# Transformer block with near and far attention, experts and feed-forward

A Trainium2 kernel in raw Bass, and a series of changes to it. Each change is traced through the code, then its result is given.

The kernel runs one block over 2048 tokens with five engines that are ordered only by explicit semaphores. A 32-step main loop pairs one attention head group of a 256-token chunk (`c = i // 4`, `h = i % 4`) with one expert of a 512-token quarter (`q = i // 8`, `e = i % 8`). The Tensor engine fills PSUM banks 0 to 7 with scores, projections and mixing products; Activation and Vector evacuate them; Activation applies `Exp` and `Tanh`; Vector takes maxima, sums and transposes and forms the expert products. Pool computes far-attention scores and outputs, which the sync engine routes through DRAM into `ofar_tok`. Most step buffers have two slots chosen by `i % 2` or `q % 2`, and a counting semaphore guards each reuse of a slot or bank.

## The inputs

The reference program's inputs, by name, type and shape:

~~~text
L0_attn_x: float32 [1, 2048, 128]
L0_attn_ln1_g: float32 [128]
L0_attn_ln1_b: float32 [128]
L0_attn_qkv_w: float32 [128, 384]
L0_attn_qkv_b: float32 [384]
L0_attn_gate_w: float32 [128, 128]
L0_attn_gate_b: float32 [128]
L0_attn_out_w: float32 [128, 128]
L0_attn_out_b: float32 [128]
L0_attn_pos_bias: float32 [38, 16]
L0_attn_ln2_g: float32 [128]
L0_attn_ln2_b: float32 [128]
L0_attn_fc1_w: float32 [128, 512]
L0_attn_fc1_b: float32 [512]
L0_attn_fc2_w: float32 [512, 128]
L0_attn_fc2_b: float32 [128]
L0_ffn_router_weight: float32 [8, 128]
L0_ffn_router_bias: float32 [8]
L0_ffn_gate_up_proj: float32 [8, 128, 256]
L0_ffn_gate_up_bias: float32 [8, 256]
L0_ffn_down_proj: float32 [8, 128, 128]
L0_ffn_down_bias: float32 [8, 128]
~~~

## The kernel

This version passes the check below. Parts that the changes do not touch are left out, as marked.

~~~python
import concourse.bass as bass
from concourse import mybir
from contextlib import ExitStack
TOKENS, D = 2048, 128
TILES = TOKENS // 128
QUARTERS, QT = 4, 4
HEADS, HD = 16, 8
HG = HEADS // 4
WINDOW = 64
FF, EXPERTS, INNER = 512, 8, 128
FC = FF // 128
EPS = 1e-5
CLOSED = -1e30
FAR = (48, 64, 96, 128, 192)
NFAR = len(FAR)
LIMIT, ALPHA = 7.0, 1.702
STEPS = 32
C_G1, C_B1, C_G2, C_B2, C_BQ, C_BK, C_GU, C_F1 = 0, 1, 2, 3, 4, 5, 6, 22
N_COLS = C_F1 + FC
R_QKV, R_GATE, R_ROUTER, R_OUT, R_FC2 = 0, 384, 512, 520, 648
N_ROW = 776
def shifted_pieces(n, first_tile):
# ... lines 23 to 29 left out
def build(nc, x, ident, anti, headmask, before, onehot, cols, row, far_bias, band, w_tok, w_qk_router,
          gate_up, down, down_bias, fc1, fc2, out_w, out):
    fp32, fp32r = mybir.dt.float32, mybir.dt.float32r
    ALU, ACT, AX = mybir.AluOpType, mybir.ActivationFunctionType, mybir.AxisListType
    qkv_dram = nc.dram_tensor("qkv_scratch", (128, 4, 3, TILES, 32), fp32, kind="Internal").ap()
    far_dram = nc.dram_tensor("far_scratch", (QUARTERS, 4, 4, 32, QT * 36), fp32, kind="Internal").ap()
    with ExitStack() as ctx:
        def sb(name, shape, dt=fp32):
            return ctx.enter_context(nc.sbuf_tensor(name, shape, dt))
        def sem(name):
            return ctx.enter_context(nc.semaphore(name))
# ... lines 41 to 113 left out
        bank = [ctx.enter_context(nc.psum_tensor(f"bank{i}", [128, 512], fp32)) for i in range(8)]
# ... lines 115 to 131 left out
        S = {n: sem(n) for n in names}
        SPLITS = ([(wtok_hi, wtok_lo, 0, 512), (wqk_hi, wqk_lo, 0, 264)]
                  + [(gu_hi, gu_lo, 512 * i, 512) for i in range(4)] + [(fc1_hi, fc1_lo, 0, 512)])
        SPLIT_SRC = [w_tok, w_qk_router] + [gate_up[:, 512 * i:512 * i + 512] for i in range(4)] + [fc1]
        N_GU = 3
# ... lines 137 to 139 left out
        FAR_SHIFT = (0, 2, 3, 4, 6)
        N_SMALL = 16 * 14
        N_MAT = 16 * 4
        with nc.Block() as block:
            @block.sync
            def _(sp):
# ... lines 146 to 150 left out
                sp.dma_start(cols_sb[:], cols).then_inc(small_in, 16)
                sp.dma_start(row_sb[:], row.to_broadcast([128, N_ROW])).then_inc(small_in, 16)
                for s in range(2):
                    n = SPLITS[s][3]
                    sp.dma_start(stage[:, s, 0:n], SPLIT_SRC[s]).then_inc(stage_in[s], 16)
                sp.dma_start(headmask_sb[:], headmask).then_inc(small_in, 16)
                sp.dma_start(anti_raw, anti).then_inc(small_in, 16)
                sp.dma_start(before_sb[:], before.to_broadcast([128, EXPERTS * EXPERTS])).then_inc(small_in, 16)
                sp.dma_start(onehot_raw[:], onehot).then_inc(small_in, 16)
                for j in range(4):
# ... lines 161 to 167 left out
                for s in range(2, 4):
                    sp.wait_ge(S["split_done"], s - 1)
                    sp.dma_start(stage[:, s % 2, :], SPLIT_SRC[s]).then_inc(stage_in[s % 2], 16)
                def keys48(q):
                    for j in range(4):
                        for half in range(2):
                            n, r0, rs0 = (1, 16, 0) if half else (2, 0, 16)
                            for g0, g1, s0, back, skip in shifted_pieces(n, QT * q):
                                for w in (1, 2):
                                    dst = kv48[32 * j + r0:32 * j + r0 + 16, q % 2, w - 1, :, :].rearrange(
                                        "p (g t) x -> p g t x", g=4)[:, g0:g1, skip:QT, :]
                                    src = by_g[s0:s0 + g1 - g0, rs0:rs0 + 16, j, w,
                                               QT * q - back + skip:QT * q - back + QT, :]
                                    sp.dma_start(dst, src.rearrange("g r t x -> r g t x")).then_inc(k48_in[q], 16)
                for q in range(QUARTERS):
# ... lines 183 to 190 left out
                            dst = (hg_kv[32 * j:32 * j + 32, w - 1, :, QT * q:QT * q + QT, :] if w else
                                   hg_q[32 * j:32 * j + 32, q % 2, :, :].rearrange("p (g t) x -> p g t x", g=4))
                            sp.dma_start(dst,
                                         by_g[:, :, j, w, QT * q:QT * q + QT, :].rearrange("g r t x -> r g t x")
                                         ).then_inc(hg_in[q], 16)
                    if q == 0:
                        sp.wait_ge(S["zeroed"], 1)
                    if q < 2:
                        keys48(q)
                    if q == 0:
                        for s in range(4, len(SPLITS)):
                            sp.wait_ge(S["split_done"], s - 1)
                            sp.dma_start(stage[:, s % 2, :], SPLIT_SRC[s]).then_inc(stage_in[s % 2], 16)
                for q in range(QUARTERS):
                    sp.wait_ge(S["ofar_done"], q + 1)
                    if q + 2 < QUARTERS:
                        keys48(q + 2)
                    sp.wait_ge(S["inv_done"], q + 1)
                    for j in range(4):
                        sp.dma_start(far_dram[q, j].rearrange("g r n -> r g n"),
                                     ofar[32 * j:32 * j + 32, q % 2, :, :].rearrange("p (g t) x -> p g (t x)", g=4)
                                     ).then_inc(far_out[q], 16)
                    sp.wait_ge(far_out[q], 64)
                    if q >= 1:
                        sp.wait_ge(S["mix2"], q)
                    sp.dma_start(ofar_tok[:].rearrange("p j t x -> p j (t x)"),
                                 far_dram[q].rearrange("j g r n -> (g r) j n")).then_inc(far_in[q], 16)
                ov = out.rearrange("(t p) c -> p t c", p=128)
                for q in range(QUARTERS):
                    sp.wait_ge(S["y_done"], q + 1)
                    sp.dma_start(ov[:, QT * q:QT * q + QT, :], x_sb[:, QT * q:QT * q + QT, :]).then_inc(stored, 16)
                sp.wait_ge(stored, 16 * QUARTERS)
            def k48_total(q):
                return 16 * sum(4 * 2 * len(shifted_pieces(n, QT * q)) for n in (1, 2))
            @block.gpsimd
            def _(pool):
                P = nc.gpsimd
                chain = [0]
                def link(ins):
                    chain[0] += 1
                    ins.then_inc(S["pool_chain"], 1)
                    pool.wait_ge(S["pool_chain"], chain[0])
# ... lines 233 to 238 left out
                def split(s):
# ... lines 240 to 248 left out
                    P.tensor_tensor(flat2(lo)[:, at:at + n], raw, flat2(hi)[:, at:at + n].bitcast(fp32),
                                    ALU.subtract).then_inc(S["split_done"], 1)
                split(0)
                split(1)
# ... lines 253 to 268 left out
                def far_scores(q):
# ... lines 270 to 275 left out
                    for f, n in enumerate(FAR_SHIFT):
# ... lines 277 to 280 left out
                        else:
                            for g0, g1, s0, back, skip in shifted_pieces(n, QT * q):
# ... lines 283 to 285 left out
                                last = P.tensor_tensor(pv[:, g0:g1, skip:QT, :],
                                                       qv[:, g0:g1, skip:QT, :],
                                                       hg_kv[:, 0, s0:s0 + g1 - g0, t0 + skip:t0 + QT, :], ALU.mult)
                        link(last)
                        p8 = prod[:].rearrange("p (n d) -> p n d", d=HD)
                        t4 = tree[:].rearrange("p (n d) -> p n d", d=4)
                        link(P.tensor_tensor(t4, p8[:, :, 0:4], p8[:, :, 4:8], ALU.add))
                        link(P.tensor_tensor(t4[:, :, 0:2], t4[:, :, 0:2], t4[:, :, 2:4], ALU.add))
                        link(P.tensor_tensor(sfar[:, q % 2, f, :], t4[:, :, 0], t4[:, :, 1], ALU.add))
                        s3 = sfar[:, q % 2, f, :].rearrange("p (s h) -> p s h", h=HG)
                        last = P.tensor_tensor(s3, s3, far_bias_sb[:, f, :].unsqueeze(1).to_broadcast(
                            [128, 4 * QT, HG]), ALU.add)
                        if q == 0:
                            link(last)
                            s4 = sfar[:, 0, f, :].rearrange("p (g t h) -> p g t h", g=4, t=QT)
                            if f == 0:
                                link(P.memset(s4[:, 0, 0, :], CLOSED))
                                for j in range(4):
                                    last = P.memset(s4[32 * j:32 * j + 16, 1, 0, :], CLOSED)
                                    link(last)
                            else:
                                full, part = n // 4, n % 4
                                if full:
                                    last = P.memset(s4[:, :, 0:full, :], CLOSED)
                                if part:
                                    last = P.memset(s4[:, 0:part, full, :], CLOSED)
                    last.then_inc(S["sfar_done"], 1)
                def far_output(q):
                    pool.wait_ge(S["mall_done"], 8 * q + 8)
                    P.tensor_tensor(sfar[:, q % 2, :, :], sfar[:, q % 2, :, :],
                                    mall[:, q % 2].rearrange("p g t h -> p (g t h)").unsqueeze(1).to_broadcast(
                                        [128, NFAR, 4 * QT * HG]), ALU.subtract).then_inc(S["far_sh"], 1)
                    pool.wait_ge(S["far_exp"], q + 1)
                    if q >= 2:
                        pool.wait_ge(far_out[q - 2], 64)
                    ov = ofar[:, q % 2, :, 0:32].rearrange("p (g t) x -> p g t x", g=4)
                    pv = prod[:].rearrange("p (g t x) -> p g t x", g=4, t=QT)
                    for f, n in enumerate(FAR_SHIFT):
                        pf = sfar[:, q % 2, f, :].rearrange("p (g n) -> p g n", g=4)
                        if f == 0:
                            a = pf.unsqueeze(3).to_broadcast([128, 4, QT * HG, HD])
                            b = kv48[:, q % 2, 1, :, :].rearrange("p (g t) (h d) -> p g (t h) d", g=4, d=HD)
                            o = ofar[:, q % 2, :, 0:32].rearrange("p s (h d) -> p s h d", d=HD)
                            link(P.tensor_tensor(
                                o, sfar[:, q % 2, 0, :].rearrange("p (s h) -> p s h", h=HG).unsqueeze(3).to_broadcast(
                                    [128, 4 * QT, HG, HD]),
                                kv48[:, q % 2, 1, :, :].rearrange("p s (h d) -> p s h d", d=HD), ALU.mult))
                            continue
                        pieces = [p for p in shifted_pieces(n, QT * q) if p[4] < QT]
                        for g0, g1, s0, back, skip in pieces:
                            t0 = QT * q - back
                            last = P.tensor_tensor(
                                pv[:, g0:g1, skip:QT, :].rearrange("p g t (h d) -> p g (t h) d", d=HD),
                                pf[:, g0:g1, skip * HG:].unsqueeze(3).to_broadcast(
                                    [128, g1 - g0, (QT - skip) * HG, HD]),
                                hg_kv[:, 1, s0:s0 + g1 - g0, t0 + skip:t0 + QT, :].rearrange(
                                    "p g t (h d) -> p g (t h) d", d=HD), ALU.mult)
                        link(last)
                        for g0, g1, s0, back, skip in pieces:
                            last = P.tensor_tensor(ov[:, g0:g1, skip:QT, :], ov[:, g0:g1, skip:QT, :],
                                                   pv[:, g0:g1, skip:QT, :], ALU.add)
                        if f < NFAR - 1:
                            link(last)
                        else:
                            last.then_inc(S["ofar_done"], 1)
# ... lines 351 to 354 left out
                P.tensor_tensor(x_sb[:], x_sb[:], row_sb[:, R_FC2:R_FC2 + D].unsqueeze(1).to_broadcast(
                    [128, TILES, D]), ALU.add).then_inc(S["bias_added"], 1)
                P.tensor_scalar(gate[:], gate[:], 0.5, 0.5, ALU.mult, ALU.add).then_inc(S["gate_done"], 1)
                far_scores(1)
                split(len(SPLITS) - 1)
# ... lines 360 to 371 left out
            def _(act):
                A = nc.scalar
                def col(c):
                    return cols_sb[:, c:c + 1]
                act.wait_ge(S["aggr_done"], 1)
                A.activation(sd[:, 0, :], mv[:, :, 1], ACT.Sqrt, bias=EPS).then_inc(S["sd_done"], 1)
                act.wait_ge(S["dve_chain"], 3)
                A.activation(sd[:, 1, :], rs[:, 1, :], ACT.Sqrt, bias=EPS).then_inc(S["sd_done"], 1)
                for q in range(QUARTERS):
                    ts = slice(512 * q, 512 * q + 512)
# ... lines 382 to 389 left out
                    act.wait_ge(S["qk_ps"], 2 * q + 1)
                    A.activation(qt[:, ts], bank[2][:], ACT.Identity, bias=col(C_BQ)).then_inc(S["qt_done"], 1)
                    act.wait_ge(S["qk_ps"], 2 * q + 2)
                    A.activation(kt[:, 32 + 512 * q:32 + 512 * q + 512], bank[3][:], ACT.Identity,
                                 bias=col(C_BK)).then_inc(S["kt_done"], 1)
                act.wait_ge(S["logit_sh"], 1)
                A.activation(logit[:], logit[:], ACT.Exp).then_inc(S["logit_exp"], 1)
                for q in range(QUARTERS):
                    act.wait_ge(S["gate_pre"], QT * q + QT)
                    t = slice(QT * q, QT * q + QT)
                    A.activation(gate[:, t, :], gate[:, t, :], ACT.Tanh, scale=0.5).then_inc(S["gate_tanh"], 1)
                act.wait_ge(small_in, N_SMALL)
                act.wait_ge(S["zeroed"], 1)
# ... lines 403 to 410 left out
                def v_blocks(q):
                    act.wait_ge(hg_in[q], 16 * 12)
                    if q >= 2:
                        act.wait_ge(S["o_pv"], 8 * (q - 1) + 4)
                    for j in range(4):
                        last = A.copy(vbd[32 * j:32 * j + 32, q % 2, :, :, j].rearrange("p (g t) x -> p g (t x)", g=4),
                                      hg_kv[32 * j:32 * j + 32, 1, :, QT * q:QT * q + QT, :].rearrange(
                                          "p g t x -> p g (t x)"))
                    last.then_inc(S["vbd_done"], 1)
                def near_out(c):
                    act.wait_ge(S["o_pv"], 4 * c + 4)
                    if c == 0:
                        act.wait_ge(qkv_out[QUARTERS - 1], 16)
                    if c >= 4 and c % 2 == 0:
                        act.wait_ge(S["o_tr"], c // 2 - 1)
                    A.copy(onear[:, (c // 2) % 2, 256 * (c % 2):256 * (c % 2) + 256], bank[2][:, 0:256]
                           ).then_inc(S["o_done"], 1)
                def far_weights(q):
                    act.wait_ge(S["far_sh"], q + 1)
                    A.activation(sfar[:, q % 2, :, :], sfar[:, q % 2, :, :], ACT.Exp).then_inc(S["far_exp"], 1)
                def mix_evac(q):
                    act.wait_ge(S["mix_tr"], q + 1)
                    A.copy(mix_t, bank[7][:]).then_inc(S["mixt_done"], 1)
                v_blocks(0)
                for i in range(STEPS + 1):
                    if i < STEPS:
                        act.wait_ge(S["shifted"], i + 1)
                        A.activation(prob[:, i % 2, :, :], prob[:, i % 2, :, :], ACT.Exp).then_inc(S["near_exp"], 1)
                    if i >= 1:
                        act.wait_ge(S["g_half"], i)
                        A.activation(th_act[:, (i - 1) % 2, :], g_act[:, (i - 1) % 2, :], ACT.Tanh, scale=ALPHA
                                     ).then_inc(S["g_tanh"], 1)
                    if i < STEPS:
                        e = i % EXPERTS
                        act.wait_ge(S["gate_ps"], i + 1)
                        if i >= 2:
                            act.wait_ge(S["glu_done"], i - 1)
                        A.activation(g_act[:, i % 2, :], bank[3][:], ACT.Identity,
                                     bias=col(C_GU + 2 * e)).then_inc(S["g_raw"], 1)
                        act.wait_ge(S["up_ps"], i + 1)
                        if i >= 2:
                            act.wait_ge(S["down_ps"], i - 1)
                        A.activation(u_act[:, i % 2, :], bank[4][:], ACT.Identity,
                                     bias=up_bias1[:, e:e + 1]).then_inc(S["u_raw"], 1)
                    if i % 4 == 1 and i > 4:
                        near_out(i // 4 - 1)
                    if i % 8 == 1 and i > 8:
                        far_weights(i // 8 - 1)
                    if i % 8 == 5 and i // 8 < QUARTERS - 1:
                        v_blocks(i // 8 + 1)
                    if i % 8 == 7 and i > 8:
                        mix_evac(i // 8 - 1)
                near_out(7)
                far_weights(3)
                mix_evac(3)
                act.wait_ge(S["stats2"], 1)
                A.activation(sd[:, 0, :], mv[:, :, 1], ACT.Sqrt, bias=EPS).then_inc(S["sd_done"], 1)
                for q in range(QUARTERS):
                    act.wait_ge(S["h2_aff"], q + 1)
                    A.copy(xt_hi[:, 512 * q:512 * q + 512], xf[:, q % 2, :]).then_inc(S["h2_hi"], 1)
                    for f in range(FC):
                        act.wait_ge(S["fc1_ps"], FC * q + f + 1)
                        if q >= 2 and f == 0:
                            act.wait_ge(S["fc2_ps"], q - 1)
                        A.activation(hid[:, q % 2, f, :], bank[2 + f][:], ACT.Gelu,
                                     bias=col(C_F1 + f)).then_inc(S["hid_done"], 1)
            @block.vector
            def _(dve):
                V = nc.vector
                chain = [0]
                def link(ins):
                    chain[0] += 1
                    ins.then_inc(S["dve_chain"], 1)
                    dve.wait_ge(S["dve_chain"], chain[0])
                def col(c):
                    return cols_sb[:, c:c + 1]
                for t in range(TILES):
# ... lines 488 to 511 left out
                def operands(q):
# ... lines 513 to 524 left out
                    V.tensor_tensor(xn_lo[:, q % 2, :], xf[:, q % 2, :], xn_hi[:, q % 2, :].bitcast(fp32),
                                    ALU.subtract).then_inc(S["h_lo"], 1)
                def tokens(q):
                    if q == 0:
# ... lines 529 to 550 left out
                V.tensor_tensor(logit[:], logit[:], logit_m[:, 0, :].unsqueeze(2).to_broadcast(
                    [128, TILES, EXPERTS]), ALU.subtract).then_inc(S["logit_sh"], 1)
                dve.wait_ge(S["logit_exp"], 1)
                dve.wait_ge(S["consts_done"], 1)
# ... lines 555 to 582 left out
                def masked_q(c):
                    dve.wait_ge(S["qt_done"], c // 2 + 1)
                    if c >= 2:
                        dve.wait_ge(S["score_ps"], 4 * (c - 1))
                    for j in range(4):
                        last = V.tensor_scalar(qm[:, c % 2, j, :], qt[:, 256 * c:256 * c + 256],
                                               headmask_sb[:, j:j + 1], None, ALU.mult)
                    last.then_inc(S["qm_done"], 1)
                def far_max(q):
                    dve.wait_ge(S["sfar_done"], q + 1)
                    V.tensor_reduce(mfar[:, q % 2].rearrange("p g t h -> p (g t h)"),
                                    sfar[:, q % 2, :, :].rearrange("p f n -> p n f"), AX.X, ALU.max
                                    ).then_inc(S["mfar_done"], 1)
                def sums_and_transpose(i):
                    c, h = i // 4, i % 4
                    q, tl = c // 2, 2 * (c % 2)
                    dve.wait_ge(S["near_exp"], i + 1)
                    if i >= 2:
                        dve.wait_ge(S["o_pv"], i - 1)
                    V.tensor_reduce(lsum[:, q % 2, :, tl:tl + 2, h].rearrange("p g t -> p t g"),
                                    prob[:, i % 2].rearrange("p (t g) w -> p t g w", t=2), AX.X, ALU.add
                                    ).then_inc(S["sum_done"], 1)
                    V.transpose(prob_t[:, i % 2].rearrange("p s w -> p (s w)"),
                                prob[:, i % 2].rearrange("p s w -> p (s w)")).then_inc(S["probt_done"], 1)
                def expert_out(i):
                    dve.wait_ge(S["g_tanh"], i + 1)
                    V.scalar_tensor_tensor(out=th_act[:, i % 2, :], in0=th_act[:, i % 2, :], scalar=1.0,
                                           in1=g_act[:, i % 2, :], op0=ALU.add, op1=ALU.mult).then_inc(S["glu_done"], 1)
                    dve.wait_ge(S["glu_done"], i + 1)
                    V.tensor_tensor(u_act[:, i % 2, :], th_act[:, i % 2, :], u_act[:, i % 2, :], ALU.mult
                                    ).then_inc(S["gu_done"], 1)
                    dve.wait_ge(S["gu_done"], i + 1)
                    dve.wait_ge(S["wrep_ps"], i + 1)
                    V.tensor_tensor(u_act[:, i % 2, :], u_act[:, i % 2, :], bank[5][:], ALU.mult
                                    ).then_inc(S["act_done"], 1)
                def acc_out(q):
                    dve.wait_ge(S["down_ps"], EXPERTS * (q + 1))
                    t = slice(QT * q, QT * q + QT)
                    if q == 0:
                        dve.wait_ge(S["bias_added"], 1)
                    V.tensor_tensor(x_sb[:, t, :], x_sb[:, t, :], bank[6][:].rearrange("p (t c) -> p t c", c=D),
                                    ALU.add).then_inc(S["acc_done"], 1)
                def far_sum(q):
                    dve.wait_ge(S["far_exp"], q + 1)
                    if q >= 2:
                        dve.wait_ge(far_out[q - 2], 64)
                    dve.wait_ge(S["sum_done"], 8 * q + 8)
                    link(V.tensor_reduce(lfar[:, q % 2, :], sfar[:, q % 2, :, :].rearrange("p f n -> p n f"),
                                         AX.X, ALU.add))
                    link(V.tensor_tensor(lfar[:, q % 2, :], lfar[:, q % 2, :],
                                         lsum[:, q % 2].rearrange("p g t h -> p (g t h)"), ALU.add))
                    if q == 0:
                        dve.wait_ge(S["zeroed"], 1)
                    V.reciprocal(ofar[:, q % 2, :, 32:36], lfar[:, q % 2, :].rearrange("p (s h) -> p s h", h=HG)
                                 ).then_inc(S["inv_done"], 1)
                def mix_heads(q):
                    t = slice(QT * q, QT * q + QT)
                    dve.wait_ge(far_in[q], 16)
                    dve.wait_ge(S["o_tr"], q + 1)
                    if q >= 1:
                        dve.wait_ge(S["mix_tr"], q)
                    if q == 0:
                        dve.wait_ge(S["gate_done"], 1)
                    V.tensor_tensor(mix, bank[7][:].rearrange("p (t x j) -> p t x j", t=QT, j=4),
                                    ofar_tok[:, :, :, 0:32].rearrange("p j t x -> p t x j"), ALU.add
                                    ).then_inc(S["mix1"], 1)
                    dve.wait_ge(S["mix1"], q + 1)
                    for tt in range(QT):
                        last = V.tensor_tensor(
                            mix[:, tt].rearrange("p (h d) j -> p h d j", d=HD),
                            mix[:, tt].rearrange("p (h d) j -> p h d j", d=HD),
                            ofar_tok[:, :, tt, 32:36].rearrange("p j h -> p h j").unsqueeze(2).to_broadcast(
                                [128, HG, HD, 4]), ALU.mult)
                    last.then_inc(S["mix2"], 1)
                    dve.wait_ge(S["mix2"], q + 1)
                    V.tensor_tensor(mix.rearrange("p t x j -> p t (x j)"), mix.rearrange("p t x j -> p t (x j)"),
                                    gate[:, t, :], ALU.mult).then_inc(S["mix_done"], 1)
                def residual(q):
                    t = slice(QT * q, QT * q + QT)
                    dve.wait_ge(S["attn_ps"], q + 1)
                    V.tensor_tensor(xn0[:, t, :], xn0[:, t, :], bank[7][:].rearrange("p (t c) -> p t c", c=D),
                                    ALU.add).then_inc(S["x1_done"], 1)
                    dve.wait_ge(S["x1_done"], q + 1)
                    for tt in range(QT * q, QT * q + QT):
                        last = V.bn_stats(stats[:, tt, :], xn0[:, tt, :])
                    last.then_inc(S["stats_done"], 1)
                def clips(i):
                    dve.wait_ge(S["g_raw"], i + 1)
                    V.tensor_scalar(g_act[:, i % 2, :], g_act[:, i % 2, :], LIMIT, 0.5, ALU.min, ALU.mult
                                    ).then_inc(S["g_half"], 1)
                    dve.wait_ge(S["u_raw"], i + 1)
                    V.tensor_scalar(u_act[:, i % 2, :], u_act[:, i % 2, :], 1.0 - LIMIT, 1.0 + LIMIT, ALU.max, ALU.min
                                    ).then_inc(S["u_clip"], 1)
                masked_q(0)
                far_max(0)
                for i in range(STEPS):
                    c, h = i // 4, i % 4
                    q, tl = c // 2, 2 * (c % 2)
                    dve.wait_ge(S["score_ps"], i + 1)
                    V.tensor_reduce(mnear[:, i % 2, :], bank[i % 2][:].rearrange("p (s w) -> p s w", w=WINDOW),
                                    AX.X, ALU.max).then_inc(S["near_max"], 1)
                    dve.wait_ge(S["near_max"], i + 1)
                    if i % 8 == 0:
                        dve.wait_ge(S["mfar_done"], q + 1)
                        if q >= 2:
                            dve.wait_ge(S["far_sh"], q - 1)
                    mv_ = mall[:, q % 2, :, tl:tl + 2, h].rearrange("p g t -> p t g")
                    V.tensor_tensor(mv_, mnear[:, i % 2, :].rearrange("p (t g) -> p t g", t=2),
                                    mfar[:, q % 2, :, tl:tl + 2, h].rearrange("p g t -> p t g"), ALU.max
                                    ).then_inc(S["mall_done"], 1)
                    dve.wait_ge(S["mall_done"], i + 1)
                    if i >= 2:
                        dve.wait_ge(S["probt_done"], i - 1)
                    V.tensor_tensor(prob[:, i % 2].rearrange("p (t g) w -> p t g w", t=2),
                                    bank[i % 2][:].rearrange("p (t g w) -> p t g w", t=2, w=WINDOW),
                                    mv_.unsqueeze(3).to_broadcast([128, 2, 4, WINDOW]), ALU.subtract
                                    ).then_inc(S["shifted"], 1)
                    if i >= 1:
                        clips(i - 1)
                        sums_and_transpose(i - 1)
                        expert_out(i - 1)
                    if h == 1 and c + 1 < 8:
                        masked_q(c + 1)
                    if i % 8 == 1 and i > 8:
                        acc_out(q - 1)
                    if i % 8 == 2 and i > 8:
                        far_sum(q - 1)
                    if i % 8 == 5 and q + 1 < QUARTERS:
                        far_max(q + 1)
                    if i % 8 == 6 and q >= 1:
                        mix_heads(q - 1)
                    if i % 8 == 1 and q >= 2:
                        residual(q - 2)
                clips(STEPS - 1)
                sums_and_transpose(STEPS - 1)
                expert_out(STEPS - 1)
                acc_out(3)
                residual(2)
                far_sum(3)
                mix_heads(3)
                residual(3)
                dve.wait_ge(S["stats_done"], 1 + QUARTERS)
                for t in range(TILES):
                    last = V.bn_aggr(mv[:, t, :], stats[:, t, :])
                last.then_inc(S["stats2"], 1)
                dve.wait_ge(S["sd_done"], 3)
                link(V.reciprocal(rs[:, 0, :], sd[:, 0, :]))
                for q in range(QUARTERS):
                    for t in range(QT * q, QT * q + QT):
                        last = V.tensor_scalar(gate[:, t, :], xn0[:, t, :], mv[:, t, 0:1], rs[:, 0, t:t + 1],
                                               ALU.subtract, ALU.mult)
                    last.then_inc(S["normed"], 1)
                def ffn_operands(q):
                    ts = slice(512 * q, 512 * q + 512)
                    dve.wait_ge(S["h2_tr"], q + 1)
                    if q >= 2:
                        dve.wait_ge(S["h2_lo"], q - 1)
                    V.tensor_scalar(xf[:, q % 2, :], bank[q % 2][:], col(C_G2), col(C_B2), ALU.mult, ALU.add
                                    ).then_inc(S["h2_aff"], 1)
                    dve.wait_ge(S["h2_hi"], q + 1)
                    V.tensor_tensor(xt_lo[:, ts], xf[:, q % 2, :], xt_hi[:, ts].bitcast(fp32), ALU.subtract
                                    ).then_inc(S["h2_lo"], 1)
                def ffn_out(q):
# ... lines 746 to 756 left out
            def _(pe):
                E = nc.tensor
# ... lines 759 to 805 left out
                for q in range(QUARTERS):
# ... lines 807 to 812 left out
                    last.then_inc(S["w_tr"], 1)
                def scores(i):
                    c, h = i // 4, i % 4
                    b = bank[i % 2]
                    if h == 0:
                        pe.wait_ge(S["qm_done"], c + 1)
                        pe.wait_ge(S["kt_done"], c // 2 + 1)
                    if i == 0:
                        pe.wait_ge(S["consts_done"], 1)
                        pe.wait_ge(S["x_lo"], QUARTERS)
                        pe.wait_ge(S["xf_done"], QUARTERS)
                        pe.wait_ge(S["zeroed"], 1)
                    if i >= 2:
                        pe.wait_ge(S["shifted"], i - 1)
                    n0 = 0
                    if c == 0:
                        E.matmul(b[:, 0:WINDOW], anti_sb[:], band0_hi[:, h, :], start=True, stop=False,
                                 skip_group_check=True)
                        E.matmul(b[:, 32:WINDOW], anti_sb[:], band_lo[:, h, 32:], start=False, stop=False,
                                 skip_group_check=True)
                        n0 = 1
                    n = 8 - n0
                    for k, part in enumerate((band_hi, band_lo)):
                        E.matmul(b[:, WINDOW * n0:512].rearrange("p (s w) -> p s w", w=WINDOW), anti_sb[:],
                                 part[:, h, :].unsqueeze(1).to_broadcast([128, n, WINDOW]),
                                 start=(k == 0 and n0 == 0), stop=False, skip_group_check=True)
                    for s in range(8):
                        for j in range(4):
                            last = E.matmul(b[32 * j:32 * j + 32, WINDOW * s:WINDOW * s + WINDOW],
                                            qm[32 * h:32 * h + 32, c % 2, j, 32 * s:32 * s + 32],
                                            kt[32 * h:32 * h + 32, 256 * c + 32 * s:256 * c + 32 * s + WINDOW],
                                            start=False, stop=True, skip_group_check=True,
                                            tile_position=(32 * h, 32 * j))
                    last.then_inc(S["score_ps"], 1)
                def weighted_v(i):
                    c, h = i // 4, i % 4
                    if h == 0:
                        pe.wait_ge(S["vbd_done"], c // 2 + 1)
                        if c >= 1:
                            pe.wait_ge(S["o_done"], c)
                    pe.wait_ge(S["probt_done"], i + 1)
                    if i == 0:
                        pe.wait_ge(S["qt_done"], QUARTERS)
                    for s in range(8):
                        st = 8 * c + s
                        for half in range(2):
                            kst = st - 1 + half
                            if kst < 0:
                                continue
                            slot, tile, g = (kst // 16) % 2, (kst // 4) % QT, kst % 4
                            last = E.matmul(bank[2][32 * h:32 * h + 32, 32 * s:32 * s + 32],
                                            vbd[:, slot, QT * g + tile, 8 * h:8 * h + 8, :].rearrange("p x j -> p (x j)"),
                                            prob_t[:, i % 2, s, 32 * half:32 * half + 32],
                                            start=(half == 0 or st == 0), stop=(half == 1), skip_group_check=True,
                                            tile_position=(0, 32 * h))
                    last.then_inc(S["o_pv"], 1)
                def experts_in(i):
                    q, e = i // EXPERTS, i % EXPERTS
                    ts = slice(512 * q, 512 * q + 512)
                    if i == 0:
                        pe.wait_ge(S["kt_done"], QUARTERS)
                        pe.wait_ge(S["gate_pre"], TILES)
                    if q == 0 and e % 2 == 0:
                        pe.wait_ge(S["split_done"], N_GU + e // 2)
                    for half, done, b, free in ((0, "gate_ps", 3, "g_raw"), (1, "up_ps", 4, "u_raw")):
                        if i >= 1:
                            pe.wait_ge(S[free], i)
                        ws = slice(INNER * half, INNER * half + INNER)
                        three(bank[b][:], gu_hi[:, e, ws], gu_lo[:, e, ws], xt_hi[:, ts], xt_lo[:, ts]
                              ).then_inc(S[done], 1)
                def weight_rows(i):
                    q, e = i // EXPERTS, i % EXPERTS
                    if e == 0:
                        pe.wait_ge(S["w_lo"], q + 1)
                    if i >= 1:
                        pe.wait_ge(S["act_done"], i)
                    E.matmul(bank[5][:], onehot_sb[:, e, :], w3[0:40, 512 * q:512 * q + 512], start=True, stop=True
                             ).then_inc(S["wrep_ps"], 1)
                def experts_out(i):
                    q, e = i // EXPERTS, i % EXPERTS
                    if e == 0:
                        if q == 0:
                            pe.wait_ge(S["db_done"], 1)
                            pe.wait_ge(S["logit_sh"], 1)
                        else:
                            pe.wait_ge(S["acc_done"], q)
                        for tt in range(QT):
                            t = QT * q + tt
                            E.matmul(bank[6][:, 128 * tt:128 * tt + 128], w3[:, 128 * t:128 * t + 128], db3[:],
                                     start=(tt == 0), stop=False, skip_group_check=True)
                    pe.wait_ge(S["act_done"], i + 1)
                    for tt in range(QT):
                        last = E.matmul(bank[6][:, 128 * tt:128 * tt + 128], u_act[:, i % 2, 128 * tt:128 * tt + 128],
                                        down_sb[:, e, :], start=False, stop=(e == EXPERTS - 1), skip_group_check=True)
                    last.then_inc(S["down_ps"], 1)
                def heads_to_tokens(q):
                    pe.wait_ge(S["o_done"], 2 * q + 2)
                    if q == 0:
                        pe.wait_ge(S["w_lo"], QUARTERS)
                    else:
                        pe.wait_ge(S["x1_done"], q)
                    for tt in range(QT):
                        last = E.transpose(bank[7][:, 128 * tt:128 * tt + 128],
                                           onear[:, q % 2, 128 * tt:128 * tt + 128], ident_sb[:])
                    last.then_inc(S["o_tr"], 1)
                def mix_to_channels(q):
                    pe.wait_ge(S["mix_done"], q + 1)
                    for tt in range(QT):
                        last = E.transpose(bank[7][:, 128 * tt:128 * tt + 128],
                                           mix[:, tt].rearrange("p x j -> p (x j)"), ident_sb[:])
                    last.then_inc(S["mix_tr"], 1)
                def attention_out(q):
                    if q == 0:
                        pe.wait_ge(mat_in, 32)
                    pe.wait_ge(S["mixt_done"], q + 1)
                    for tt in range(QT):
                        last = E.matmul(bank[7][:, 128 * tt:128 * tt + 128], mix_t[:, 128 * tt:128 * tt + 128],
                                        outw_sb[:], start=True, stop=True)
                    last.then_inc(S["attn_ps"], 1)
                for i in range(STEPS + 2):
                    if i < STEPS:
                        scores(i)
                    if i >= 2:
                        weighted_v(i - 2)
                        experts_out(i - 2)
                    if 1 <= i <= STEPS:
                        weight_rows(i - 1)
                    if i < STEPS:
                        experts_in(i)
                    if i % 8 == 5 and i > 8:
                        heads_to_tokens(i // 8 - 1)
                    if i % 8 == 7 and i > 8:
                        mix_to_channels(i // 8 - 1)
                    if i % 8 == 0 and i > 8:
                        attention_out(i // 8 - 2)
                heads_to_tokens(3)
                mix_to_channels(3)
                attention_out(3)
                def ffn_transposes(q):
                    pe.wait_ge(S["normed"], QUARTERS + q + 1)
                    if q >= 2:
                        pe.wait_ge(S["h2_aff"], q - 1)
                    for tt in range(QT):
                        last = E.transpose(bank[q % 2][:, 128 * tt:128 * tt + 128], gate[:, QT * q + tt, :], ident_sb[:])
                    last.then_inc(S["h2_tr"], 1)
                def ffn_up(q):
                    ts = slice(512 * q, 512 * q + 512)
                    pe.wait_ge(S["h2_lo"], q + 1)
                    for f in range(FC):
                        if q >= 1:
# ... lines 963 to 986 left out
def kernel(**inputs):
# ... lines 988 to 994 left out
    def by_group(w):
        return w.reshape(w.shape[:-1] + (4, 4, 8)).swapaxes(-1, -2).reshape(w.shape)
# ... lines 997 to 1023 left out
    aps = [nc.dram_tensor(k, v.shape, mybir.dt.from_np(v.dtype), kind="ExternalInput").ap() for k, v in arrays.items()]
    y = nc.dram_tensor("y", (TOKENS, D), mybir.dt.float32, kind="ExternalOutput").ap()
# ... lines 1026 to 1029 left out
~~~

## The check

Each version is built for the chip and then run in the instruction-level simulator with its race detector on. The run must end, and the outputs must be finite and agree with the reference within bounds. A version can fail by a data race (a PSUM bank conflict among them), a semaphore race, a deadlock, NaN or inf, wrong values, a read of memory that it has not written, or a refusal by the build. The simulator fills memory that was never written with NaN and refuses most reads of bytes that still belong to an earlier tile.

## Change 1, to the kernel above

~~~diff
--- before.py
+++ after.py
@@ -432,26 +432,24 @@
                     act.wait_ge(S["mix_tr"], q + 1)
                     A.copy(mix_t, bank[7][:]).then_inc(S["mixt_done"], 1)
                 v_blocks(0)
-                for i in range(STEPS + 1):
-                    if i < STEPS:
-                        act.wait_ge(S["shifted"], i + 1)
-                        A.activation(prob[:, i % 2, :, :], prob[:, i % 2, :, :], ACT.Exp).then_inc(S["near_exp"], 1)
-                    if i >= 1:
-                        act.wait_ge(S["g_half"], i)
-                        A.activation(th_act[:, (i - 1) % 2, :], g_act[:, (i - 1) % 2, :], ACT.Tanh, scale=ALPHA
-                                     ).then_inc(S["g_tanh"], 1)
-                    if i < STEPS:
-                        e = i % EXPERTS
-                        act.wait_ge(S["gate_ps"], i + 1)
-                        if i >= 2:
-                            act.wait_ge(S["glu_done"], i - 1)
-                        A.activation(g_act[:, i % 2, :], bank[3][:], ACT.Identity,
-                                     bias=col(C_GU + 2 * e)).then_inc(S["g_raw"], 1)
-                        act.wait_ge(S["up_ps"], i + 1)
-                        if i >= 2:
-                            act.wait_ge(S["down_ps"], i - 1)
-                        A.activation(u_act[:, i % 2, :], bank[4][:], ACT.Identity,
-                                     bias=up_bias1[:, e:e + 1]).then_inc(S["u_raw"], 1)
+                for i in range(STEPS):
+                    e = i % EXPERTS
+                    act.wait_ge(S["gate_ps"], i + 1)
+                    if i >= 2:
+                        act.wait_ge(S["glu_done"], i - 1)
+                    A.activation(g_act[:, i % 2, :], bank[3][:], ACT.Identity,
+                                 bias=col(C_GU + 2 * e)).then_inc(S["g_raw"], 1)
+                    act.wait_ge(S["up_ps"], i + 1)
+                    if i >= 2:
+                        act.wait_ge(S["down_ps"], i - 1)
+                    A.activation(u_act[:, i % 2, :], bank[4][:], ACT.Identity,
+                                 bias=up_bias1[:, e:e + 1]).then_inc(S["u_raw"], 1)
+                    act.wait_ge(S["shifted"], i + 1)
+                    if i >= 2:
+                        act.wait_ge(S["probt_done"], i - 1)
+                    A.activation(prob[:, i % 2, :, :], prob[:, i % 2, :, :], ACT.Exp).then_inc(S["near_exp"], 1)
+                    act.wait_ge(S["g_half"], i + 1)
+                    A.activation(th_act[:, i % 2, :], g_act[:, i % 2, :], ACT.Tanh, scale=ALPHA).then_inc(S["g_tanh"], 1)
                     if i % 4 == 1 and i > 4:
                         near_out(i // 4 - 1)
                     if i % 8 == 1 and i > 8:
~~~

The change reorders the Activation loop so that each step evacuates the gate and up projections first and then runs `Exp` and `Tanh` for that same step, with an added `probt_done` wait. Two things are to be checked: whether `clips(i)` can raise `g_half` to `i + 1` without needing anything the waiting Activation engine issues later, and whether `th_act[:, i % 2, :]` has been fully read before `Tanh` overwrites it.

In step `i` Activation has raised `g_raw`, `u_raw` and `near_exp` to `i + 1` before it waits for `g_half` at `i + 1`. `clips(i)` runs in Vector step `i + 1`, or after the loop for `i = 31`. On the way Vector needs `near_exp` and `g_tanh` at `i`, both from Activation step `i - 1`, and `score_ps` at `i + 2`. Before `scores(i + 1)` the Tensor engine passes `experts_in(i)`, which needs `g_raw` and `u_raw` at `i`, and `weighted_v(i - 2)`, whose `o_done` count at `i = 4c + 2` comes from `near_out(c - 1)` in Activation step `4c + 1`. `far_sum(q - 1)` at Vector step `8q + 2` needs `far_exp` from Activation step `8q + 1`. Every need is met by an earlier step.

The slot `th_act[:, i % 2, :]` was last read by the product in `expert_out(i - 2)`, which raises `gu_done` to `i - 1`. Vector waits for that count in step `i - 1`, two steps before `clips(i)` raises `g_half` to `i + 1`. `Tanh` waits for that `g_half`, so the read is over.

Verdict: it passes the check.

Result: the version passed the check.

## Change 2, on top of change 1

~~~diff
--- before.py
+++ after.py
@@ -456,7 +456,7 @@
                         far_weights(i // 8 - 1)
                     if i % 8 == 5 and i // 8 < QUARTERS - 1:
                         v_blocks(i // 8 + 1)
-                    if i % 8 == 7 and i > 8:
+                    if i % 8 == 6 and i > 8:
                         mix_evac(i // 8 - 1)
                 near_out(7)
                 far_weights(3)
@@ -664,13 +664,6 @@
                     for tt in range(QT * q, QT * q + QT):
                         last = V.bn_stats(stats[:, tt, :], xn0[:, tt, :])
                     last.then_inc(S["stats_done"], 1)
-                def clips(i):
-                    dve.wait_ge(S["g_raw"], i + 1)
-                    V.tensor_scalar(g_act[:, i % 2, :], g_act[:, i % 2, :], LIMIT, 0.5, ALU.min, ALU.mult
-                                    ).then_inc(S["g_half"], 1)
-                    dve.wait_ge(S["u_raw"], i + 1)
-                    V.tensor_scalar(u_act[:, i % 2, :], u_act[:, i % 2, :], 1.0 - LIMIT, 1.0 + LIMIT, ALU.max, ALU.min
-                                    ).then_inc(S["u_clip"], 1)
                 masked_q(0)
                 far_max(0)
                 for i in range(STEPS):
@@ -690,13 +683,18 @@
                                     ).then_inc(S["mall_done"], 1)
                     dve.wait_ge(S["mall_done"], i + 1)
                     if i >= 2:
-                        dve.wait_ge(S["probt_done"], i - 1)
+                        dve.wait_ge(S["near_exp"], i - 1)
                     V.tensor_tensor(prob[:, i % 2].rearrange("p (t g) w -> p t g w", t=2),
                                     bank[i % 2][:].rearrange("p (t g w) -> p t g w", t=2, w=WINDOW),
                                     mv_.unsqueeze(3).to_broadcast([128, 2, 4, WINDOW]), ALU.subtract
                                     ).then_inc(S["shifted"], 1)
+                    dve.wait_ge(S["g_raw"], i + 1)
+                    V.tensor_scalar(g_act[:, i % 2, :], g_act[:, i % 2, :], LIMIT, 0.5, ALU.min, ALU.mult
+                                    ).then_inc(S["g_half"], 1)
+                    dve.wait_ge(S["u_raw"], i + 1)
+                    V.tensor_scalar(u_act[:, i % 2, :], u_act[:, i % 2, :], 1.0 - LIMIT, 1.0 + LIMIT, ALU.max, ALU.min
+                                    ).then_inc(S["u_clip"], 1)
                     if i >= 1:
-                        clips(i - 1)
                         sums_and_transpose(i - 1)
                         expert_out(i - 1)
                     if h == 1 and c + 1 < 8:
@@ -707,15 +705,13 @@
                         far_sum(q - 1)
                     if i % 8 == 5 and q + 1 < QUARTERS:
                         far_max(q + 1)
-                    if i % 8 == 6 and q >= 1:
+                    if i % 8 == 5 and q >= 1:
                         mix_heads(q - 1)
-                    if i % 8 == 1 and q >= 2:
-                        residual(q - 2)
-                clips(STEPS - 1)
+                    if i % 8 == 7 and q >= 1:
+                        residual(q - 1)
                 sums_and_transpose(STEPS - 1)
                 expert_out(STEPS - 1)
                 acc_out(3)
-                residual(2)
                 far_sum(3)
                 mix_heads(3)
                 residual(3)
~~~

The change inlines `clips` into the same Vector step, makes the `prob` write wait on `near_exp` instead of `probt_done`, and moves `mix_evac`, `mix_heads` and `residual` to other steps. Two things are to be checked: whether `V.transpose` has finished reading `prob[:, i % 2]` before it is overwritten, and whether `attention_out` can raise `attn_ps` while the Vector engine waits in `residual(q - 1)`.

`V.transpose` for step `i - 2` reads `prob[:, i % 2]` in Vector step `i - 1`. `expert_out(i - 2)` follows it, and Vector waits there for its own `glu_done` and `gu_done` at `i - 1`, then in step `i` for `near_max` and `mall_done` at `i + 1`, before the subtraction. The Trainium skill's PSUM page calls the VectorE queue strict FIFO, and its VectorE page says a semaphore or one intervening instruction clears even a same-engine read-after-write. The transpose is over; `Exp` also waits for `probt_done` at `i - 1`.

`residual(q - 1)` in Vector step `8q + 7` waits for `attn_ps` at `q`, which Tensor iteration `8q + 8` raises. Vector has by then raised `shifted` to `8q + 8` and `probt_done` and `act_done` to `8q + 7`, and has seen `u_raw` at `8q + 8`. Those counts, with the `qm_done` at `2q + 3` that `masked_q` raised in step `8q + 5` when `q < 3`, admit everything ahead of `attention_out`. Its `mixt_done` comes from Activation step `8q + 6`, fed by `mix_to_channels` in iteration `8q + 7`, which needs `mix_done` from Vector step `8q + 5`. For `q = 3` the iteration is 32, inside `STEPS + 2`.

Verdict: it passes the check.

Result: the version passed the check.

## Change 3, to the kernel above

~~~diff
--- before.py
+++ after.py
@@ -717,7 +717,6 @@
                 sums_and_transpose(STEPS - 1)
                 expert_out(STEPS - 1)
                 acc_out(3)
-                residual(2)
                 far_sum(3)
                 mix_heads(3)
                 residual(3)
~~~

The change removes the call `residual(2)` that follows `acc_out(3)` after the Vector engine's main loop. Two things are to be checked: whether the remaining `residual` calls raise `x1_done` to the count that `heads_to_tokens(3)` waits for, and whether they cover every quarter of `xn0` so that `stats_done` reaches `1 + QUARTERS`.

Each call of `residual(q)` adds one to `x1_done`. Inside the loop, `if i % 8 == 1 and q >= 2:` runs `residual(0)` at step 17 and `residual(1)` at step 25, so the count is 2 when the loop ends. The only call left is `residual(3)`, which stands after `mix_heads(3)`. On the Tensor engine `heads_to_tokens(3)` executes `pe.wait_ge(S["x1_done"], q)` with `q = 3`.

The circle closes there. Vector enters `mix_heads(3)` and waits for `o_tr` at 4; the three earlier `heads_to_tokens` calls gave 3. The fourth increment lies behind the wait for `x1_done` at 3, and the third `x1_done` lies in `residual(3)`, behind `mix_heads(3)`. Activation stands in `mix_evac(3)` for `mix_tr` at 4, which `mix_to_channels(3)` raises after `heads_to_tokens(3)`.

The calls cover quarters 0, 1 and 3 of `xn0`, so quarter 2 gets no attention output, and `stats_done` could receive at most three of the four quarter increments. `residual(3)` would itself wait for `x1_done` at 4 with only 3. Both stand after `mix_heads(3)` in Vector's order, so the deadlock comes first.

Verdict: it deadlocks.

Result: the version deadlocked.

~~~text
DeadlockException: Deadlock detected!
simulate(): machine quiescent with 49 timeline(s) still parked — deadlock:
  core 0 I-1159: parked on SemWait { wait: SyncWait { sync_type: semaphore, id: 197, ant_name: Some("mix_tr"), wait_mode: sem_ge_imm, wait_value: Some(4), wait_reg: None }, receive_overhead_ns: 8 }
  core 0 I-1161: parked on DeviceAcquire { device: Engine { engine: Activation, component: WAIT_STAGE }, role: OTHER, parts: DeviceParts { mask: 65535, mode: 0 } }
  core 0 I-1163: parked on DeviceAcquire { device: Engine { engine: Activation, component: WAIT_STAGE }, role: OTHER, parts: DeviceParts { mask: 65535, mode: 0 } }
  core 0 I-1165: parked on DeviceAcquire { device: Engine { engine: Activation, component: WAIT_STAGE }, role: OTHER, parts: DeviceParts { mask: 65535, mode: 0 } }
[cut]
~~~
